# A change to a kernel

A Trainium2 kernel in Tile. Each change is traced through the code before it is run; then its result is given, and at the end why.

## The inputs

From the reference program:

~~~python
kernel_name = 'mk_conv_preact_d1_conv_nchw512_2eafdf'
def setup_inputs(seed: int = 0):
    np.random.seed(seed)
    _w = jnp.asarray
    def _rec_inputs():
        import jax
        import jax.numpy as jnp
        _gk = jax.random.key(seed)
        x = -0.0002928 + 1 * jax.random.normal(jax.random.fold_in(_gk, 1), (8, 512, 32, 32), jnp.float32)
        return x
    x = _rec_inputs()
    def _L0_conv_setup():
        import jax, jax.numpy as jnp
        import numpy as np
        B, C1, C2, N, F, HEADS, E = (8, 512, 512, 2, 32, 4, 0.5)
        C = int(C2 * E)
        HD = C // HEADS
        BN_EPS = 0.001
        def conv2d(x, w, pad):
            return jax.lax.conv_general_dilated(x, w, (1, 1), [(pad, pad), (pad, pad)], dimension_numbers=('NCHW', 'OIHW', 'NCHW'))
        def bn_eval(x, p):
            g, b, m, v = p
            s = (g / jnp.sqrt(v + BN_EPS))[:, None, None]
            return (x - m[:, None, None]) * s + b[:, None, None]
        def cbs(x, w, p, pad):
            return jax.nn.silu(bn_eval(conv2d(x, w, pad), p))
        def bot_attention(x, qkv_w, rw, rh):
            b, c, h, w = x.shape
            hw = h * w
            qkv = conv2d(x, qkv_w, 0).reshape(b, 3, HEADS, HD, hw)
            q, k, v = (qkv[:, 0], qkv[:, 1], qkv[:, 2])
            r = (rw + rh).reshape(1, HEADS, HD, hw)
            logits = jnp.einsum('bhdi,bhdj->bhij', q, k + r) * HD ** (-0.5)
            a = jax.nn.softmax(logits, axis=-1)
            out = jnp.einsum('bhij,bhdj->bhdi', a, v)
            return out.reshape(b, c, h, w)
        key = jax.random.key(seed)
        ks = iter(jax.random.split(key, 32))
        def nrm(shape, s=0.05):
            return jax.random.normal(next(ks), shape, jnp.float32) * s
        def bnp(cc):
            return jnp.stack([1.0 + 0.1 * jax.random.normal(next(ks), (cc,), jnp.float32), 0.1 * jax.random.normal(next(ks), (cc,), jnp.float32), 0.1 * jax.random.normal(next(ks), (cc,), jnp.float32), 0.5 + jax.random.uniform(next(ks), (cc,), jnp.float32)])
        return {'x': jax.random.normal(next(ks), (B, C1, F, F), jnp.float32), 'cv1_w': nrm((2 * C, C1, 1, 1)), 'cv1_bn': bnp(2 * C), 'cv2_w': nrm((C2, (2 + N) * C, 1, 1)), 'cv2_bn': bnp(C2), 'm_cv1_w': nrm((N, C, C, 3, 3)), 'm_cv1_bn': jnp.stack([bnp(C) for _ in range(N)]), 'm_qkv_w': nrm((N, 3 * C, C, 1, 1)), 'm_rw': jax.random.normal(next(ks), (N, 1, HEADS, HD, 1, F), jnp.float32), 'm_rh': jax.random.normal(next(ks), (N, 1, HEADS, HD, F, 1), jnp.float32), 'm_cv2_w': nrm((N, C, C, 1, 1)), 'm_cv2_bn': jnp.stack([bnp(C) for _ in range(N)])}
    _L0_conv_all = _L0_conv_setup()
    _L0_conv_in = {k: v for k, v in _L0_conv_all.items() if k in ('cv1_w', 'cv1_bn', 'cv2_w', 'cv2_bn', 'm_cv1_w', 'm_cv1_bn', 'm_qkv_w', 'm_rw', 'm_rh', 'm_cv2_w', 'm_cv2_bn', )}
    del _L0_conv_all
    return {
        "x": x,
        "L0_conv_cv1_w": _L0_conv_in["cv1_w"],
        "L0_conv_cv1_bn": _L0_conv_in["cv1_bn"],
        "L0_conv_cv2_w": _L0_conv_in["cv2_w"],
        "L0_conv_cv2_bn": _L0_conv_in["cv2_bn"],
        "L0_conv_m_cv1_w": _L0_conv_in["m_cv1_w"],
        "L0_conv_m_cv1_bn": _L0_conv_in["m_cv1_bn"],
        "L0_conv_m_qkv_w": _L0_conv_in["m_qkv_w"],
        "L0_conv_m_rw": _L0_conv_in["m_rw"],
        "L0_conv_m_rh": _L0_conv_in["m_rh"],
        "L0_conv_m_cv2_w": _L0_conv_in["m_cv2_w"],
        "L0_conv_m_cv2_bn": _L0_conv_in["m_cv2_bn"],
    }
~~~

## The kernel

This version passes the check below. Parts that the changes do not touch are left out, as marked.

~~~python
from contextlib import ExitStack
from types import SimpleNamespace
import concourse.bass as bass
import concourse.tile as tile
from concourse import mybir
from concourse._compat import with_exitstack
from concourse.bass import ts
from concourse.masks import make_identity
F32 = mybir.dt.float32
I32 = mybir.dt.int32
AF = mybir.ActivationFunctionType
ALU = mybir.AluOpType
AX = mybir.AxisListType
PSUM = bass.MemoryType.PSUM
PE = mybir.EngineType.PE
P = 128
BN_EPS = 1e-3
GN_EPS = 1e-5
GROUP = 16
HD = 64
SUM_MAX, SUM_MIN = 1e18, 1e-18
@with_exitstack
# ... lines 23 to 38 left out
):
    nc = tc.nc
    B, C1, HW = x.shape
    C2 = out.shape[1]
    N, C = m_cv1_w.shape[:2]
    F = m_rw.shape[2]
    NX = C1 // P
    NM = C // P
    NO = C2 // P
    NJ = HW // P
    HALF = 512
    NH = HW // HALF
    ROWS = HALF // F
    SCALE = HD**-0.5
    NPOS = 6
    NT = F // 4
    const = ctx.enter_context(tc.tile_pool(name="const", bufs=1))
    fast = ctx.enter_context(ExitStack())
    act = fast.enter_context(tc.tile_pool(name="act", bufs=1))
    def load_x(pool, b, c, bufs):
        xt = pool.tile([P, HW], F32, tag="x", name="x", bufs=bufs)
        src = x[b, ts(c, P), :] if isinstance(b, int) else x[bass.ds(b, 1), ts(c, P), :][0]
        nc.sync.dma_start(xt, src)
        return xt
    xs = [load_x(act, 0, c, NX) for c in range(NX)]
    def ring(shape, name):
        return const.tile(shape, F32, tag="u", name=name, bufs=4)
    def load_w1():
        w = ring([P, NX, 2 * C], "w1")
        nc.sync.dma_start(w, cv1_w.rearrange("(k p) o -> p k o", p=P))
        return w
    def load_w2():
        nk = (2 + N) * NM // 2
        ws = [ring([P, nk, C2], f"w2_{i}") for i in range(2)]
        for i, w in enumerate(ws):
            nc.sync.dma_start(w, cv2_w[ts(i, nk * P), :].rearrange("(k p) o -> p k o", p=P))
        return ws
    w1 = load_w1()
    bn_chunks = []
    def bn_slot(src, n):
        at = len(bn_chunks)
        for c in range(n):
            bn_chunks.append(src[ts(c, P), :])
        return at
    bn_cv1 = bn_slot(cv1_bn, NX)
    bn_m1 = [bn_slot(m_cv1_bn[n], NM) for n in range(N)]
    bn_m2 = [bn_slot(m_cv2_bn[n], NM) for n in range(N)]
    bn_cv2 = bn_slot(cv2_bn, NO)
    NBN = len(bn_chunks)
    bnp = const.tile([P, NBN, 4], F32, name="bnp")
    for i, src in enumerate(bn_chunks):
        nc.gpsimd.dma_start(bnp[:, i, :], src)
    qkv_sb = const.tile([P, N, NM, 3 * C], F32, name="qkv_sb")
    m2_sb = const.tile([P, N, NM, C], F32, name="m2_sb")
    rw_sb = const.tile([P, N, NM, F], F32, name="rw_sb")
    rh_sb = const.tile([P, N, NM, F], F32, name="rh_sb")
    def load_bottleneck(n):
        nc.sync.dma_start(qkv_sb[:, n], m_qkv_w[n].rearrange("(k p) o -> p k o", p=P))
        nc.sync.dma_start(rw_sb[:, n], m_rw[n].rearrange("(k p) f -> p k f", p=P))
        nc.sync.dma_start(rh_sb[:, n], m_rh[n].rearrange("(k p) f -> p k f", p=P))
        nc.sync.dma_start(m2_sb[:, n], m_cv2_w[n].rearrange("(k p) o -> p k o", p=P))
    ident = const.tile([P, P], F32, name="ident")
    make_identity(nc, ident)
    ones = const.tile([P, HD], F32, name="ones")
    nc.gpsimd.memset(ones, 1.0)
    gmat = const.tile([P, P // GROUP, GROUP], F32, name="gmat")
# ... lines 105 to 114 left out
    mhalf = const.tile([P, max(NBN, NX)], F32, name="mhalf")
    nc.gpsimd.memset(mhalf, -0.5)
    ypad = []
    for n in range(N + 1):
        yp = const.tile([P, NM, F + 2, F], F32, name=f"ypad{n}")
        for c in range(NM):
            nc.gpsimd.memset(yp[:, c, 0, :], 0.0)
            nc.gpsimd.memset(yp[:, c, F + 1, :], 0.0)
        ypad.append(yp)
    sh = const.tile([P, NBN], F32, name="sh")
    bh = const.tile([P, NBN], F32, name="bh")
    rstd = const.tile([P, NBN], F32, name="rstd")
    nc.vector.tensor_scalar(rstd, bnp[:, :, 3], BN_EPS, None, ALU.add)
    nc.gpsimd.tensor_tensor(rstd, rstd, mhalf[:, :NBN], ALU.pow)
    nc.vector.scalar_tensor_tensor(sh, bnp[:, :, 0], 0.5, rstd, ALU.mult, ALU.mult)
    nc.vector.tensor_tensor(bh, bnp[:, :, 2], sh, ALU.mult)
    nc.vector.scalar_tensor_tensor(bh, bnp[:, :, 1], 0.5, bh, ALU.mult, ALU.subtract)
    for at in bn_m1:
        nc.vector.tensor_scalar(sh[:, at : at + NM], sh[:, at : at + NM], 1 / 24, None, ALU.mult)
    u_dram = [
        [[tc.dram_tile([P, NPOS, 3, P], F32, name=f"u{n}{oc}{k}") for k in range(NM)] for oc in range(NM)]
        for n in range(N)
    ]
    def make_u(n, oc, k):
        raw = act.tile([P, 9, P], F32, tag="pt", name="raw", bufs=3)
        nc.sync.dma_start(raw, m_cv1_w[n, ts(k, P), :, ts(oc, P)])
        g0, g1, g2 = (raw[:, 3 * r : 3 * r + 3, :] for r in range(3))
        u = ring([P, NPOS, 3, P], "u_new")
        tmp = act.tile([P, 3, 3, P], F32, tag="wt", name="u_tmp", bufs=1)
        even, odd, wide = tmp[:, 0], tmp[:, 1], tmp[:, 2]
        nc.scalar.mul(u[:, 0], g0, 6.0)
        nc.scalar.mul(u[:, 5], g2, 24.0)
        nc.scalar.mul(odd, g1, -4.0)
        nc.vector.tensor_tensor(even, g0, g2, ALU.add)
        nc.vector.scalar_tensor_tensor(u[:, 1], even, -4.0, odd, ALU.mult, ALU.add)
        nc.vector.scalar_tensor_tensor(u[:, 2], even, -4.0, odd, ALU.mult, ALU.subtract)
        nc.vector.scalar_tensor_tensor(wide, g2, 4.0, g0, ALU.mult, ALU.add)
        nc.vector.scalar_tensor_tensor(u[:, 3], g1, 2.0, wide, ALU.mult, ALU.add)
        nc.vector.scalar_tensor_tensor(u[:, 4], g1, -2.0, wide, ALU.mult, ALU.add)
        nc.gpsimd.dma_start(u_dram[n][oc][k], u)
        return u
    def load_u(n, oc, k):
        u = ring([P, NPOS, 3, P], "u")
        nc.sync.dma_start(u, u_dram[n][oc][k])
        return u
    NSUM = B * N * NM * NH
    QP = 2 * HALF // P
    sums_all = const.tile([P, NSUM, QP], F32, name="sums_all")
    def img(ap):
        return ap.rearrange("p (h w) -> p h w", w=F)
    def inner(yp, c, half):
        return yp[:, c, 1 + half * ROWS : 1 + (half + 1) * ROWS, :].rearrange("p h w -> p (h w)")
    def stages(act, small, ps_big, ps_av, n_pt):
        def silu_parts(ps, k):
            h = act.tile([P, HALF], F32, tag="h", name="h", bufs=2)
            t = act.tile([P, HALF], F32, tag="t", name="t", bufs=2)
            nc.scalar.activation(h, ps, AF.Identity, scale=sh[:, k : k + 1], bias=bh[:, k : k + 1])
            nc.scalar.activation(t, h, AF.Tanh)
            return h, t
        def silu(dst, ps, k):
            h, t = silu_parts(ps, k)
            nc.vector.scalar_tensor_tensor(dst, t, 1.0, h, ALU.add, ALU.mult)
        def conv1x1(w_of, rhs_of, nk, ks=None, ps=None):
            if ps is None:
                ps = ps_big.tile([P, NH, HALF], F32, tag="big", name="ps")
            for k in range(nk) if ks is None else ks:
                for half in range(NH):
                    nc.tensor.matmul(
                        ps[:, half, :], w_of(k), rhs_of(k, half), start=(k == 0), stop=(k == nk - 1)
                    )
            return ps
        def rows_in(yp, k):
            v = act.tile([P, NPOS, NT, F + 2], F32, tag="pt", name="v_in", bufs=n_pt)
            nc.gpsimd.memset(v[:, :, :, 0:1], 0.0)
            nc.gpsimd.memset(v[:, :, :, F + 1 : F + 2], 0.0)
            tmp = act.tile([P, 3, NT, 2, F], F32, tag="wt", name="w_tmp", bufs=1)
            y = yp[:, k]
            def rows(a, n=1, step=1):
                return bass.AP(
                    tensor=y.tensor, offset=y[:, a : a + 1, :].offset,
                    ap=[y.ap[0], [4 * F, NT], [step * F, n], [1, F]],
                )
            def flat(ap):
                return ap.rearrange("p t a w -> p t (a w)")
            ba, ec, g = tmp[:, 0], tmp[:, 1], tmp[:, 2]
            nc.vector.scalar_tensor_tensor(
                flat(ba), flat(rows(1, 2)), -4.0, flat(rows(3, 2)), ALU.mult, ALU.add
            )
            nc.vector.tensor_tensor(flat(ec), flat(rows(3, 2)), flat(rows(1, 2)), ALU.subtract)
            nc.vector.tensor_tensor(g, rows(0, 2, 5), rows(2, 2), ALU.subtract)
            def to(pos):
                return v[:, pos, :, 1 : F + 1]
            stt, tt = nc.vector.scalar_tensor_tensor, nc.vector.tensor_tensor
            b_, a_, e_, c_, g0, g1 = ba[:, :, 0], ba[:, :, 1], ec[:, :, 0], ec[:, :, 1], g[:, :, 0], g[:, :, 1]
            tt(to(1), a_, b_, ALU.add)
            tt(to(2), a_, b_, ALU.subtract)
            stt(to(3), e_, 2.0, c_, ALU.mult, ALU.add)
            stt(to(4), e_, -2.0, c_, ALU.mult, ALU.add)
            stt(to(0), g0, 4.0, c_, ALU.mult, ALU.add)
            stt(to(5), e_, -4.0, g1, ALU.mult, ALU.add)
            return v
        def rows_out(dst, mid, end):
            m24 = act.tile([P, 2, NT * F], F32, tag="rs", name="m24", bufs=2)
            nc.scalar.copy(m24, mid[:, 1::2, :])
            sd = act.tile([P, 2, 2, NT * F], F32, tag="acc", name="sd", bufs=2)
            nc.vector.tensor_tensor(sd[:, :, 0], mid[:, 0::2, :], m24, ALU.add)
            nc.vector.tensor_tensor(sd[:, :, 1], mid[:, 0::2, :], m24, ALU.subtract)
            s_, d_, big_s, big_d = sd[:, 0, 0], sd[:, 0, 1], sd[:, 1, 0], sd[:, 1, 1]
            ends = act.tile([P, 2, NT * F], F32, tag="rs", name="ends", bufs=2)
            nc.vector.tensor_tensor(ends, end, sd[:, 0], ALU.add)
            def to(r):
                return dst.rearrange("p (t r w) -> p t r w", r=4, w=F)[:, :, r, :]
            def tiles(ap):
                return ap.rearrange("p (t w) -> p t w", w=F)
            stt = nc.vector.scalar_tensor_tensor
            nc.vector.tensor_tensor(to(0), tiles(ends[:, 0]), tiles(big_s), ALU.add)
            stt(to(1), tiles(big_d), 2.0, tiles(d_), ALU.mult, ALU.add)
            stt(to(2), tiles(big_s), 4.0, tiles(s_), ALU.mult, ALU.add)
            stt(to(3), tiles(big_d), 8.0, tiles(ends[:, 1]), ALU.mult, ALU.add)
        def gn_stats(mv, c, xt):
            st = small.tile([P, NH, 6], F32, tag="st", name="st")
            for half in range(NH):
                nc.vector.bn_stats(st[:, half, :], xt[:, ts(half, HALF)])
            nc.vector.bn_aggr(mv[:, c, :], st.rearrange("p a b -> p (a b)"))
        def gn_mean(mv):
            ps = ps_big.tile([P, NX], F32, tag="big", name="gm_ps")
            nc.tensor.matmul(ps, gmat, mv[:, :, 0], start=True, stop=True)
            gm = small.tile([P, NX], F32, tag="gm", name="gm")
            dev = small.tile([P, NX], F32, tag="dev", name="dev")
            nc.vector.tensor_copy(gm, ps)
            nc.vector.tensor_tensor(dev, mv[:, :, 0], gm, ALU.subtract)
            nc.vector.tensor_tensor(dev, dev, dev, ALU.mult)
            nc.vector.tensor_tensor(dev, dev, mv[:, :, 1], ALU.add)
            return gm, dev
        def gn_rstd(dev):
            ps = ps_big.tile([P, NX], F32, tag="big", name="gv_ps")
            nc.tensor.matmul(ps, gmat, dev, start=True, stop=True)
            gr = small.tile([P, NX], F32, tag="gr", name="gr")
            nc.vector.tensor_scalar(gr, ps, GN_EPS, None, ALU.add)
            nc.gpsimd.tensor_tensor(gr, gr, mhalf[:, :NX], ALU.pow)
            return gr
        def group_norm(xts):
            mv = small.tile([P, NX, 2], F32, tag="mv", name="mv", bufs=2)
            def stats(cs):
                for c in cs:
                    gn_stats(mv, c, xts[c])
            def apply(cs, gm, gr):
                for c in cs:
                    last = nc.vector.tensor_scalar(
                        xts[c], xts[c], gm[:, c : c + 1], gr[:, c : c + 1], ALU.subtract, ALU.mult
                    )
                return last
            stats(range(NX // 2))
            yield
            stats(range(NX // 2, NX))
            gm, dev = gn_mean(mv)
            yield
            gr = gn_rstd(dev)
            apply(range(NX // 2), gm, gr)
            yield
            yield apply(range(NX // 2, NX), gm, gr)
        def project(n, z):
            q = act.tile([P, NM, HW], F32, tag="q", name="q")
            kr = act.tile([P, NM, HW], F32, tag="k", name="kr")
            vT = act.tile([P, NJ, C], F32, tag="v", name="vT")
# ... lines 280 to 296 left out
            for j0 in range(0, NJ, per):
                ps = ps_big.tile([P, per, C], F32, tag="big", name="v_ps")
# ... lines 299 to 309 left out
        def attention_fast(n, z, at, behind):
            q, kr, vT = project(n, z)
            ao = act.tile([P, NM, HW], F32, tag="z", name="ao")
            groups = [(c, half) for c in range(NM) for half in range(NH)]
            steps = [(g, j) for g in range(len(groups)) for j in range(NJ)]
            PAIR = 2
            pairs = [steps[i : i + PAIR] for i in range(0, len(steps), PAIR)]
            pts, accs, avs = {}, {}, {}
            def logits(pair):
                g, j0 = pair[0]
                c, half = groups[g]
                pt = act.tile([P, PAIR, 2, HALF], F32, tag="pt", name="pt", bufs=n_pt)
                pts[pair[0]] = pt
                for i, (_, j) in enumerate(pair):
                    ps = ps_big.tile([P, 2, HALF], F32, tag="big", name="l_ps")
# ... lines 325 to 333 left out
                if j0 == 0:
                    accs[g] = act.tile([P, 2, HALF], F32, tag="acc", name="acc", bufs=2)
# ... lines 336 to 339 left out
            def times_v(pair):
# ... lines 341 to 343 left out
                if j0 == 0:
                    avs[g] = ps_av.tile([P, 2, HALF], F32, tag="av", name="av_ps")
# ... lines 346 to 359 left out
            def sums(g):
                ps = ps_big.tile([P, 2, HALF], F32, tag="big", name="s_ps")
# ... lines 362 to 370 left out
                rows = [act.tile([P, HALF], F32, tag=t, name="s_row", bufs=2) for t in ("h", "t")]
# ... lines 372 to 376 left out
            def total(g, s_dram):
                cs = small.tile([P, 2, QP], F32, tag="cs", name="cs", bufs=2)
                nc.sync.dma_start(cs, s_dram.rearrange("k h (i r) -> (h i) k r", r=QP))
                nc.vector.tensor_tensor(sums_all[:, at + g, :], cs[:, 0], cs[:, 1], ALU.add)
                return sums_all[:, at + g, :]
            def spread(g, s_dram):
                rs = act.tile([P, HALF], F32, tag="rs", name="rs", bufs=2)
                rc = small.tile([P, QP], F32, tag="rc", name="rc", bufs=2)
                nc.vector.reciprocal(rc, total(g, s_dram))
                r_dram = tc.dram_tile([2, HALF], F32, name=f"r_dram{at + g}")
                nc.sync.dma_start(r_dram.rearrange("h (i r) -> (h i) r", r=QP), rc)
                for hd in range(2):
                    nc.sync.dma_start(
                        rs[hd * HD : (hd + 1) * HD, :], r_dram[hd : hd + 1, :].to_broadcast([HD, HALF])
                    )
                return rs
            def scale(g, rs):
                c, half = groups[g]
                dst = ao[:, c, ts(half, HALF)]
                nc.vector.tensor_tensor(dst, dst, rs, ALU.mult)
            NQ = NJ // PAIR
# ... lines 398 to 422 left out
            rs = act.tile([P, HALF], F32, tag="rs", name="rs", bufs=2)
# ... lines 424 to 427 left out
        def attention_general(n, z):
            IB = 256
            NIB = HW // IB
            NIC = IB // P
            q, kr, vT = project(n, z)
            ao = act.tile([P, NM, HW], F32, tag="z", name="ao")
            for c in range(NM):
                for ib in range(NIB):
                    sums = small.tile([P, NIC, 2], F32, tag="sums", name="sums")
                    pts = [act.tile([P, NJ, IB], F32, tag="pt", name="gpt", bufs=n_pt) for _ in range(2)]
                    for ic in range(NIC):
                        i0 = ib * IB + ic * P
                        for hd in range(2):
                            r = slice(hd * HD, (hd + 1) * HD)
                            ps = ps_big.tile([P, NH, HALF], F32, tag="big", name="l_ps")
                            for half in range(NH):
                                nc.tensor.matmul(
                                    ps[:, half, :], q[r, c, i0 : i0 + P], kr[r, c, ts(half, HALF)],
                                    start=True, stop=True,
                                )
                            nm = small.tile([P, 1], F32, tag="nm", name="nm")
                            flat = ps.rearrange("p a b -> p (a b)")
                            nc.vector.tensor_reduce(nm, flat, AX.X, ALU.max, negate=True)
                            nc.vector.tensor_scalar(nm, nm, SCALE, None, ALU.mult)
                            e = act.tile([P, HW], F32, tag="e", name="e", bufs=1)
                            nc.scalar.activation(
                                e, flat, AF.Exp, bias=nm, scale=SCALE, accum_out=sums[:, ic, hd : hd + 1]
                            )
                            for g in range(0, NJ, 4):
                                tp = ps_av.tile([P, 4, P], F32, tag="av", name="tp")
                                for j in range(4):
                                    nc.tensor.transpose(tp[:, j, :], e[:, ts(g + j, P)], ident)
                                nc.vector.tensor_copy(pts[hd][:, g : g + 4, ts(ic, P)], tp)
                    ri = small.tile([P, NIC, 2], F32, tag="ri", name="ri")
                    nc.vector.reciprocal(ri, sums)
                    rb = small.tile([P, NIC, 2, HD], F32, tag="rb", name="rb", bufs=2)
                    nc.gpsimd.tensor_copy(rb, ri.unsqueeze(3).to_broadcast([P, NIC, 2, HD]))
                    ps = ps_av.tile([P, 2, IB], F32, tag="av", name="av_ps")
                    for ic in range(NIC):
                        nc.tensor.matmul(
                            ps[:, 1, ts(ic, P)], rb[:, ic].rearrange("p a b -> p (a b)"), ident,
                            start=True, stop=True,
                        )
                    for hd in range(2):
                        for j in range(NJ):
                            o = c * P + hd * HD
                            nc.tensor.matmul(
                                ps[hd * HD : (hd + 1) * HD, 0, :], vT[:, j, o : o + HD], pts[hd][:, j, :],
                                start=(j == 0), stop=(j == NJ - 1),
                            )
                    rs = small.tile([P, IB], F32, tag="rs", name="rs", bufs=2)
                    nc.scalar.copy(rs, ps[:, 1, :])
                    nc.vector.tensor_tensor(ao[:, c, ts(ib, IB)], ps[:, 0, :], rs, ALU.mult)
            return ao
        def cv1(w, xts, y0, y1, ocs):
            for oc in ocs:
                ps = conv1x1(lambda k: w[:, k, ts(oc, P)], lambda k, half: xts[k][:, ts(half, HALF)], NX)
                for half in range(NH):
                    dst = y0[:, oc, ts(half, HALF)] if oc < NM else inner(y1, oc - NM, half)
                    silu(dst, ps[:, half, :], bn_cv1 + oc)
        def conv3x3(n, vs, u_of):
            z = act.tile([P, NM, HW], F32, tag="z", name="z")
            for oc in range(NM):
                us = [u_of(oc, k) for k in range(NM)]
                mid = ps_big.tile([P, 4, NT * F], F32, tag="big", name="c3_mid")
                if oc % 2 == 0:
                    end = ps_av.tile([P, 2, NT * F], F32, tag="av", name="c3_end")
                else:
                    end = ps_big.tile([P, 2, NT * F], F32, tag="big", name="c3_end")
                for pos in (1, 2, 3, 4, 0, 5):
                    dst = mid[:, pos - 1, :] if 0 < pos < 5 else end[:, pos // 5, :]
                    for i in range(NM * 3):
                        k, dx = divmod(i, 3)
                        nc.tensor.matmul(
                            dst, us[k][:, pos, dx, :], vs[k][:, pos, :, dx : dx + F],
                            start=(i == 0), stop=(i == NM * 3 - 1),
                        )
                rows_out(z[:, oc, :], mid, end)
                k = bn_m1[n] + oc
                for half in range(NH):
                    part = z[:, oc, ts(half, HALF)]
                    t = act.tile([P, HALF], F32, tag="t", name="t", bufs=2)
                    nc.scalar.activation(t, part, AF.Tanh, scale=sh[:, k : k + 1], bias=bh[:, k : k + 1])
                    nc.vector.tensor_scalar(
                        part, part, sh[:, k : k + 1], bh[:, k : k + 1], ALU.mult, ALU.add
                    )
                    nc.vector.scalar_tensor_tensor(part, t, 1.0, part, ALU.add, ALU.mult)
            return z
        def m2(n, ao, yi, dst_of):
            pss = [ps_big.tile([P, NH, HALF], F32, tag="big", name="m2_ps") for _ in range(NM)]
            for half in range(NH):
                for oc in range(NM):
                    for k in range(NM):
                        nc.tensor.matmul(
                            pss[oc][:, half, :], m2_sb[:, n, k, ts(oc, P)], ao[:, k, ts(half, HALF)],
                            start=(k == 0), stop=(k == NM - 1),
                        )
            for half in range(NH):
                for oc in range(NM):
                    h, t = silu_parts(pss[oc][:, half, :], bn_m2[n] + oc)
                    nc.vector.scalar_tensor_tensor(t, t, 1.0, h, ALU.add, ALU.mult)
                    last = nc.vector.tensor_tensor(dst_of(oc, half), t, inner(yi, oc, half), ALU.add)
            return last
        def cv2_products(w2, ys, oc, ks, ps=None):
            def cat(k, half):
                part, c = divmod(k, NM)
                if part in (1, 2):
                    return inner(ys[part], c, half)
                return ys[part][:, c, ts(half, HALF)]
            nk = (2 + N) * NM
            return conv1x1(lambda k: w2[2 * k // nk][:, k % (nk // 2), ts(oc, P)], cat, nk, ks, ps)
        def cv2(b, w2, ys, begun=None):
            def rows_of(dram, oc, half):
                if isinstance(b, int):
                    return dram[b, ts(oc, P), ts(half, HALF)]
                return dram[bass.ds(b, 1), ts(oc, P), ts(half, HALF)][0]
            def residual(oc, half):
                t = act.tile([P, HALF], F32, tag="xr", name="x_res", bufs=2)
                nc.gpsimd.dma_start(t, rows_of(x, oc, half))
                return t
            pieces = [(oc, half) for oc in range(NO) for half in range(NH)]
            res = [residual(*pieces[0]), residual(*pieces[1])]
            for i, (oc, half) in enumerate(pieces):
                if half == 0:
                    ks = range((2 + N) * NM)
                    if i == 0 and begun is not None:
                        ps = cv2_products(w2, ys, oc, ks[-NM:], begun)
                    else:
                        ps = cv2_products(w2, ys, oc, ks)
                h, t = silu_parts(ps[:, half, :], bn_cv2 + oc)
                nc.vector.scalar_tensor_tensor(t, t, 1.0, h, ALU.add, ALU.mult)
                nc.vector.tensor_tensor(t, t, res.pop(0), ALU.add)
                q = nc.sync if isinstance(b, int) and i + 2 >= len(pieces) and b == B - 1 else nc.gpsimd
                q.dma_start(rows_of(out, oc, half), t)
                if i + 2 < len(pieces):
                    res.append(residual(*pieces[i + 2]))
        return SimpleNamespace(**locals())
    small = fast.enter_context(tc.tile_pool(name="small", bufs=4))
    ps_big = fast.enter_context(tc.tile_pool(name="ps_big", bufs=3, space=PSUM))
    ps_av = fast.enter_context(tc.tile_pool(name="ps_av", bufs=1, space=PSUM))
    s = stages(act, small, ps_big, ps_av, 3)
    def new_y0():
        return act.tile([P, NM, HW], F32, tag="y0", name="y0", bufs=2)
    Y0S, Y1S = range(NM), range(NM, 2 * NM)
    with tc.issue_after([*s.group_norm(xs)][-1].ins):
        us = {(0, 0): make_u(0, 0, 0), (0, 1): make_u(0, 0, 1), (1, 0): make_u(0, 1, 0)}
    y0 = new_y0()
    s.cv1(w1, xs, y0, ypad[0], [*Y1S, *Y0S])
    vs = [s.rows_in(ypad[0], k) for k in range(NM)]
    load_bottleneck(0)
    nxt = None
    for b in range(B):
        more = b + 1 < B
        get_u = make_u if b == 0 else load_u
        y1, y1n, y2 = ypad[b % 2], ypad[(b + 1) % 2], ypad[N]
        def u_of(n):
            def of(oc, k):
                return us.pop((oc, k)) if (oc, k) in us else get_u(n, oc, k)
            return of
        z = s.conv3x3(0, vs, u_of(0))
        if b == 0:
            load_bottleneck(1)
        if more:
            xs = [load_x(act, b + 1, c, NX) for c in range(NX)]
        norm = s.group_norm(xs) if more else iter(())
        wanted = [(0, 0), (0, 1), (1, 0)]
        def ahead():
            nonlocal w1
            if more and len(wanted) == 3:
                w1 = load_w1()
            next(norm, None)
            if wanted:
                at = wanted.pop(0)
                us[at] = get_u(1, *at)
        def first():
            nonlocal nxt
            if more:
                nxt = new_y0()
                s.cv1(w1, xs, nxt, y1n, Y1S[: NM // 2])
        def second():
            if more:
                s.cv1(w1, xs, nxt, y1n, Y1S[NM // 2 :])
        NG = NM * NH
        ao, check = s.attention_fast(0, z, b * N * NM * NH, {**{g: ahead for g in range(NG)}, NG: first, NG + 1: second})
        last = s.m2(0, ao, y1, lambda oc, half: inner(y2, oc, half))
        if more:
            s.cv1(w1, xs, nxt, y1n, Y0S)
        vs = [s.rows_in(y2, k) for k in range(NM)]
        with tc.issue_after(last.ins):
            check()
        z = s.conv3x3(1, vs, u_of(1))
        w2 = begun = None
        def ahead():
            nonlocal w2
            w2 = load_w2()
            if more:
                for k in range(NM):
                    us[0, k] = load_u(0, 0, k)
        def first():
            nonlocal begun
            begun = s.cv2_products(w2, (y0, y1, y2), 0, range(N * NM))
        def second():
            s.cv2_products(w2, (y0, y1, y2), 0, range(N * NM, (1 + N) * NM), begun)
        ao, check = s.attention_fast(1, z, (b * N + 1) * NM * NH, {1: ahead, NG: first, NG + 1: second})
        ylast = act.tile([P, NM, HW], F32, tag="v", name="ylast")
        last = s.m2(1, ao, y2, lambda oc, half: ylast[:, oc, ts(half, HALF)])
        with tc.issue_after(last.ins):
            check()
            if more:
                vs = [s.rows_in(y1n, k) for k in range(NM)]
        s.cv2(b, w2, (y0, y1, y2, ylast), begun)
        y0 = nxt
    ends = const.tile([P, 2], F32, name="ends")
    flat_sums = sums_all.rearrange("p a b -> p (a b)")
    nc.vector.tensor_reduce(ends[:, 0:1], flat_sums, AX.X, ALU.max)
    nc.vector.tensor_reduce(ends[:, 1:2], flat_sums, AX.X, ALU.min)
    good = const.tile([P, 1], F32, name="good")
    nc.vector.tensor_scalar(ends[:, 0:1], ends[:, 0:1], SUM_MAX, None, ALU.is_lt)
    nc.vector.tensor_scalar(ends[:, 1:2], ends[:, 1:2], SUM_MIN, None, ALU.is_gt)
    nc.vector.tensor_tensor(good, ends[:, 0:1], ends[:, 1:2], ALU.mult)
    g_ps = ps_av.tile([1, 1], F32, tag="av", name="g_ps")
    nc.tensor.matmul(g_ps, good, ones[:, 0:1], start=True, stop=True)
    n_good = const.tile([1, 1], I32, name="n_good")
    nc.vector.tensor_copy(n_good, g_ps)
    fast.close()
    held = nc.values_load(n_good[0:1, 0:1])
    with tc.If(held < P):
        with ExitStack() as gs:
            g_act = gs.enter_context(tc.tile_pool(name="g_act", bufs=1))
            g_small = gs.enter_context(tc.tile_pool(name="g_small", bufs=4))
            g_big = gs.enter_context(tc.tile_pool(name="g_big", bufs=2, space=PSUM))
            g_av = gs.enter_context(tc.tile_pool(name="g_av", bufs=2, space=PSUM))
            g = stages(g_act, g_small, g_big, g_av, 2)
            with tc.For_i(0, B, 1) as b:
                xts = [load_x(g_act, b, c, NX) for c in range(NX)]
                for _ in g.group_norm(xts):
                    pass
                g_y0 = g_act.tile([P, NM, HW], F32, tag="y0", name="y0")
                g.cv1(load_w1(), xts, g_y0, ypad[0], range(2 * NM))
                yi = ypad[0]
                for n in range(N):
                    vs = [g.rows_in(yi, k) for k in range(NM)]
                    ao = g.attention_general(n, g.conv3x3(n, vs, lambda oc, k: load_u(n, oc, k)))
                    if n + 1 < N:
                        g.m2(n, ao, yi, lambda oc, half: inner(ypad[N], oc, half))
                        yi = ypad[N]
                g_last = g_act.tile([P, NM, HW], F32, tag="v", name="ylast")
                g.m2(N - 1, ao, yi, lambda oc, half: g_last[:, oc, ts(half, HALF)])
                g.cv2(b, load_w2(), (g_y0, ypad[0], ypad[N], g_last))
_ORDER = [
    "x", "cv1_w", "cv1_bn", "cv2_w", "cv2_bn", "m_cv1_w", "m_cv1_bn", "m_qkv_w", "m_rw", "m_rh",
# ... lines 679 to 683 left out
    b, c1, f, _ = a["x"].shape
# ... lines 685 to 698 left out
def kernel(**inputs):
    import concourse.bacc as bacc
    from concourse.bass_utils import run_bass_kernel_spmd
    shape = tuple(inputs["x"].shape)
# ... lines 703 to 705 left out
    for name in _ORDER:
        a = laid[name]
        arrays[f"in_{name}_dram"] = a
        args.append(
            nc.dram_tensor(f"in_{name}_dram", a.shape, mybir.dt.from_np(a.dtype), kind="ExternalInput").ap()
        )
    flat = (shape[0], shape[1], shape[2] * shape[3])
    args.append(nc.dram_tensor("out_0_dram", flat, F32, kind="ExternalOutput").ap())
# ... lines 714 to 718 left out
~~~

## The check

Each version is built for the chip and then run in the instruction-level simulator with its race detector on. The run must end, and the outputs must be finite and agree with the reference within bounds. A version can fail by a data race, a semaphore race, a deadlock, NaN or inf, wrong values, a read of memory that it has not written, or a refusal by the build. The simulator fills memory that was never written with NaN and refuses most reads of bytes that still belong to an earlier tile. Tile gives a tile its slot at its first write; tiles of one tag take their slots in the order in which the code first writes them, while other ready work may be reordered; a deadlock over slots is found when the kernel is built.

## Change 1, to the kernel above

~~~diff
--- before.py
+++ after.py
@@ -50,8 +50,9 @@
     NH = HW // HALF
     ROWS = HALF // F
     SCALE = HD**-0.5
-    NPOS = 6
-    NT = F // 4
+    NT, NW = F // 4, F // 2
+    PAIRS = 3
+    NC = 4
     const = ctx.enter_context(tc.tile_pool(name="const", bufs=1))
     fast = ctx.enter_context(ExitStack())
     act = fast.enter_context(tc.tile_pool(name="act", bufs=1))
@@ -62,7 +63,7 @@
         return xt
     xs = [load_x(act, 0, c, NX) for c in range(NX)]
     def ring(shape, name):
-        return const.tile(shape, F32, tag="u", name=name, bufs=4)
+        return const.tile(shape, F32, tag="u", name=name, bufs=5)
     def load_w1():
         w = ring([P, NX, 2 * C], "w1")
         nc.sync.dma_start(w, cv1_w.rearrange("(k p) o -> p k o", p=P))
@@ -130,32 +131,44 @@
     nc.vector.tensor_tensor(bh, bnp[:, :, 2], sh, ALU.mult)
     nc.vector.scalar_tensor_tensor(bh, bnp[:, :, 1], 0.5, bh, ALU.mult, ALU.subtract)
     for at in bn_m1:
-        nc.vector.tensor_scalar(sh[:, at : at + NM], sh[:, at : at + NM], 1 / 24, None, ALU.mult)
+        nc.vector.tensor_scalar(sh[:, at : at + NM], sh[:, at : at + NM], 1 / 48, None, ALU.mult)
     u_dram = [
-        [[tc.dram_tile([P, NPOS, 3, P], F32, name=f"u{n}{oc}{k}") for k in range(NM)] for oc in range(NM)]
+        [[tc.dram_tile([P, NM, 2, NC, P], F32, name=f"u{n}{oc}{i}") for i in range(PAIRS)] for oc in range(NM)]
         for n in range(N)
     ]
-    def make_u(n, oc, k):
+    def new_u(name):
+        return ring([P, NM, 2, NC, P], name)
+    def make_u(n, oc, k, us):
         raw = act.tile([P, 9, P], F32, tag="pt", name="raw", bufs=3)
         nc.sync.dma_start(raw, m_cv1_w[n, ts(k, P), :, ts(oc, P)])
         g0, g1, g2 = (raw[:, 3 * r : 3 * r + 3, :] for r in range(3))
-        u = ring([P, NPOS, 3, P], "u_new")
-        tmp = act.tile([P, 3, 3, P], F32, tag="wt", name="u_tmp", bufs=1)
+        rows = act.tile([P, 6, 3, P], F32, tag="z", name="u_rows", bufs=1)
+        tmp = act.tile([P, 3, 3, P], F32, tag="k", name="u_tmp", bufs=1)
         even, odd, wide = tmp[:, 0], tmp[:, 1], tmp[:, 2]
-        nc.scalar.mul(u[:, 0], g0, 6.0)
-        nc.scalar.mul(u[:, 5], g2, 24.0)
+        stt, tt = nc.vector.scalar_tensor_tensor, nc.vector.tensor_tensor
+        nc.scalar.mul(rows[:, 4], g0, 6.0)
+        nc.scalar.mul(rows[:, 5], g2, 24.0)
         nc.scalar.mul(odd, g1, -4.0)
-        nc.vector.tensor_tensor(even, g0, g2, ALU.add)
-        nc.vector.scalar_tensor_tensor(u[:, 1], even, -4.0, odd, ALU.mult, ALU.add)
-        nc.vector.scalar_tensor_tensor(u[:, 2], even, -4.0, odd, ALU.mult, ALU.subtract)
-        nc.vector.scalar_tensor_tensor(wide, g2, 4.0, g0, ALU.mult, ALU.add)
-        nc.vector.scalar_tensor_tensor(u[:, 3], g1, 2.0, wide, ALU.mult, ALU.add)
-        nc.vector.scalar_tensor_tensor(u[:, 4], g1, -2.0, wide, ALU.mult, ALU.add)
-        nc.gpsimd.dma_start(u_dram[n][oc][k], u)
-        return u
-    def load_u(n, oc, k):
-        u = ring([P, NPOS, 3, P], "u")
-        nc.sync.dma_start(u, u_dram[n][oc][k])
+        tt(even, g0, g2, ALU.add)
+        stt(rows[:, 0], even, -4.0, odd, ALU.mult, ALU.add)
+        stt(rows[:, 1], even, -4.0, odd, ALU.mult, ALU.subtract)
+        stt(wide, g2, 4.0, g0, ALU.mult, ALU.add)
+        stt(rows[:, 2], g1, 2.0, wide, ALU.mult, ALU.add)
+        stt(rows[:, 3], g1, -2.0, wide, ALU.mult, ALU.add)
+        for i in range(PAIRS):
+            c0, c1, c2 = (rows[:, 2 * i : 2 * i + 2, c, :] for c in range(3))
+            u = us[i][:, k]
+            both = tmp[:, i, 0:2, :]
+            tt(both, c0, c2, ALU.add)
+            tt(u[:, :, 1, :], both, c1, ALU.add)
+            tt(u[:, :, 2, :], both, c1, ALU.subtract)
+            nc.scalar.mul(u[:, :, 0, :], c0, 2.0)
+            nc.scalar.mul(u[:, :, 3, :], c2, 2.0)
+            if k == NM - 1:
+                nc.gpsimd.dma_start(u_dram[n][oc][i], us[i])
+    def load_u(n, oc, i):
+        u = new_u("u")
+        nc.sync.dma_start(u, u_dram[n][oc][i])
         return u
     NSUM = B * N * NM * NH
     QP = 2 * HALF // P
@@ -183,54 +196,77 @@
                         ps[:, half, :], w_of(k), rhs_of(k, half), start=(k == 0), stop=(k == nk - 1)
                     )
             return ps
-        def rows_in(yp, k):
-            v = act.tile([P, NPOS, NT, F + 2], F32, tag="pt", name="v_in", bufs=n_pt)
-            nc.gpsimd.memset(v[:, :, :, 0:1], 0.0)
-            nc.gpsimd.memset(v[:, :, :, F + 1 : F + 2], 0.0)
-            tmp = act.tile([P, 3, NT, 2, F], F32, tag="wt", name="w_tmp", bufs=1)
-            y = yp[:, k]
-            def rows(a, n=1, step=1):
-                return bass.AP(
-                    tensor=y.tensor, offset=y[:, a : a + 1, :].offset,
-                    ap=[y.ap[0], [4 * F, NT], [step * F, n], [1, F]],
-                )
-            def flat(ap):
-                return ap.rearrange("p t a w -> p t (a w)")
-            ba, ec, g = tmp[:, 0], tmp[:, 1], tmp[:, 2]
-            nc.vector.scalar_tensor_tensor(
-                flat(ba), flat(rows(1, 2)), -4.0, flat(rows(3, 2)), ALU.mult, ALU.add
-            )
-            nc.vector.tensor_tensor(flat(ec), flat(rows(3, 2)), flat(rows(1, 2)), ALU.subtract)
-            nc.vector.tensor_tensor(g, rows(0, 2, 5), rows(2, 2), ALU.subtract)
-            def to(pos):
-                return v[:, pos, :, 1 : F + 1]
+        def tiles_in(yp):
             stt, tt = nc.vector.scalar_tensor_tensor, nc.vector.tensor_tensor
-            b_, a_, e_, c_, g0, g1 = ba[:, :, 0], ba[:, :, 1], ec[:, :, 0], ec[:, :, 1], g[:, :, 0], g[:, :, 1]
-            tt(to(1), a_, b_, ALU.add)
-            tt(to(2), a_, b_, ALU.subtract)
-            stt(to(3), e_, 2.0, c_, ALU.mult, ALU.add)
-            stt(to(4), e_, -2.0, c_, ALU.mult, ALU.add)
-            stt(to(0), g0, 4.0, c_, ALU.mult, ALU.add)
-            stt(to(5), e_, -4.0, g1, ALU.mult, ALU.add)
-            return v
-        def rows_out(dst, mid, end):
-            m24 = act.tile([P, 2, NT * F], F32, tag="rs", name="m24", bufs=2)
-            nc.scalar.copy(m24, mid[:, 1::2, :])
-            sd = act.tile([P, 2, 2, NT * F], F32, tag="acc", name="sd", bufs=2)
-            nc.vector.tensor_tensor(sd[:, :, 0], mid[:, 0::2, :], m24, ALU.add)
-            nc.vector.tensor_tensor(sd[:, :, 1], mid[:, 0::2, :], m24, ALU.subtract)
+            vs, ecs = [], []
+            for i in range(PAIRS):
+                v_all = act.tile([P, NM, 2, NC, NT * NW], F32, tag="pt", name="v_in", bufs=n_pt)
+                for k in range(NM):
+                    y = yp[:, k]
+                    def rows(a, n=1, step=1):
+                        return bass.AP(
+                            tensor=y.tensor, offset=y[:, a : a + 1, :].offset,
+                            ap=[y.ap[0], [4 * F, NT], [step * F, n], [1, F]],
+                        )
+                    def flat(ap):
+                        return ap.rearrange("p t a w -> p t (a w)")
+                    def tmp(tag):
+                        return act.tile([P, NT, 2, F], F32, tag=tag, name="w_tmp", bufs=2)
+                    e = act.tile([P, 2, NT, F + 2], F32, tag="acc", name="w_rows", bufs=2)
+                    nc.gpsimd.memset(e[:, :, :, 0:1], 0.0)
+                    nc.gpsimd.memset(e[:, :, :, F + 1 : F + 2], 0.0)
+                    to = [e[:, r, :, 1 : F + 1] for r in range(2)]
+                    if i == 0:
+                        ba = tmp("rs")
+                        stt(flat(ba), flat(rows(1, 2)), -4.0, flat(rows(3, 2)), ALU.mult, ALU.add)
+                        tt(to[0], ba[:, :, 1], ba[:, :, 0], ALU.add)
+                        tt(to[1], ba[:, :, 1], ba[:, :, 0], ALU.subtract)
+                    elif i == 1:
+                        ec = tmp("wt")
+                        ecs.append(ec)
+                        tt(flat(ec), flat(rows(3, 2)), flat(rows(1, 2)), ALU.subtract)
+                        stt(to[0], ec[:, :, 0], 2.0, ec[:, :, 1], ALU.mult, ALU.add)
+                        stt(to[1], ec[:, :, 0], -2.0, ec[:, :, 1], ALU.mult, ALU.add)
+                    else:
+                        ec, g = ecs[k], tmp("rs")
+                        tt(g, rows(0, 2, 5), rows(2, 2), ALU.subtract)
+                        stt(to[0], g[:, :, 0], 4.0, ec[:, :, 1], ALU.mult, ALU.add)
+                        stt(to[1], ec[:, :, 0], -4.0, g[:, :, 1], ALU.mult, ALU.add)
+                    v = v_all[:, k].rearrange("p r c (t j) -> p r t j c", j=NW)
+                    def pairs_of(a):
+                        return e[:, :, :, a : a + F].rearrange("p r t (j b) -> p r t j b", b=2)
+                    mid = pairs_of(1)
+                    tt(v[..., 1], mid[..., 0], mid[..., 1], ALU.add)
+                    tt(v[..., 2], mid[..., 1], mid[..., 0], ALU.subtract)
+                    tt(v[..., 0::3], pairs_of(0), pairs_of(2), ALU.subtract)
+                vs.append(v_all)
+            return vs
+        def columns_out(r, ps):
+            m2 = act.tile([P, 2, NT * NW], F32, tag="h", name="m2", bufs=2)
+            nc.scalar.copy(m2, ps[:, :, 2, :])
+            nc.vector.tensor_tensor(r[:, :, 0], ps[:, :, 1, :], m2, ALU.add)
+            nc.vector.tensor_tensor(r[:, :, 1], ps[:, :, 1, :], m2, ALU.subtract)
+            nc.vector.tensor_tensor(r[:, :, 0], ps[:, :, 0, :], r[:, :, 0], ALU.add)
+            nc.vector.scalar_tensor_tensor(r[:, :, 1], ps[:, :, 3, :], -1.0, r[:, :, 1], ALU.mult, ALU.add)
+        def rows_out(dst, r12, r34, ends):
+            sd = act.tile([P, 2, 2, 2, NT * NW], F32, tag="acc", name="sd", bufs=2)
             s_, d_, big_s, big_d = sd[:, 0, 0], sd[:, 0, 1], sd[:, 1, 0], sd[:, 1, 1]
-            ends = act.tile([P, 2, NT * F], F32, tag="rs", name="ends", bufs=2)
-            nc.vector.tensor_tensor(ends, end, sd[:, 0], ALU.add)
+            stt, tt = nc.vector.scalar_tensor_tensor, nc.vector.tensor_tensor
+            def tiles(ap):
+                return ap.rearrange("p o (t j) -> p o t j", j=NW)
             def to(r):
-                return dst.rearrange("p (t r w) -> p t r w", r=4, w=F)[:, :, r, :]
-            def tiles(ap):
-                return ap.rearrange("p (t w) -> p t w", w=F)
-            stt = nc.vector.scalar_tensor_tensor
-            nc.vector.tensor_tensor(to(0), tiles(ends[:, 0]), tiles(big_s), ALU.add)
-            stt(to(1), tiles(big_d), 2.0, tiles(d_), ALU.mult, ALU.add)
-            stt(to(2), tiles(big_s), 4.0, tiles(s_), ALU.mult, ALU.add)
-            stt(to(3), tiles(big_d), 8.0, tiles(ends[:, 1]), ALU.mult, ALU.add)
+                return dst.rearrange("p (t r j o) -> p r o t j", r=4, j=NW, o=2)[:, r]
+            def first():
+                for i, rr in enumerate((r12, r34)):
+                    tt(sd[:, i, 0], rr[:, 0], rr[:, 1], ALU.add)
+                    tt(sd[:, i, 1], rr[:, 0], rr[:, 1], ALU.subtract)
+                stt(to(1), tiles(big_d), 2.0, tiles(d_), ALU.mult, ALU.add)
+                stt(to(2), tiles(big_s), 4.0, tiles(s_), ALU.mult, ALU.add)
+            def last():
+                tt(ends, ends, sd[:, 0], ALU.add)
+                tt(to(0), tiles(ends[:, 0]), tiles(big_s), ALU.add)
+                stt(to(3), tiles(big_d), 8.0, tiles(ends[:, 1]), ALU.mult, ALU.add)
+            return first, last
         def gn_stats(mv, c, xt):
             st = small.tile([P, NH, 6], F32, tag="st", name="st")
             for half in range(NH):
@@ -488,30 +524,27 @@
         def conv3x3(n, vs, u_of):
             z = act.tile([P, NM, HW], F32, tag="z", name="z")
             for oc in range(NM):
-                us = [u_of(oc, k) for k in range(NM)]
-                mid = ps_big.tile([P, 4, NT * F], F32, tag="big", name="c3_mid")
-                if oc % 2 == 0:
-                    end = ps_av.tile([P, 2, NT * F], F32, tag="av", name="c3_end")
-                else:
-                    end = ps_big.tile([P, 2, NT * F], F32, tag="big", name="c3_end")
-                for pos in (1, 2, 3, 4, 0, 5):
-                    dst = mid[:, pos - 1, :] if 0 < pos < 5 else end[:, pos // 5, :]
-                    for i in range(NM * 3):
-                        k, dx = divmod(i, 3)
-                        nc.tensor.matmul(
-                            dst, us[k][:, pos, dx, :], vs[k][:, pos, :, dx : dx + F],
-                            start=(i == 0), stop=(i == NM * 3 - 1),
-                        )
-                rows_out(z[:, oc, :], mid, end)
-                k = bn_m1[n] + oc
+                us = u_of(oc)
+                r = act.tile([P, 2, 2, 2, NT * NW], F32, tag="acc", name="r_mid", bufs=2)
+                ends = act.tile([P, 2, 2, NT * NW], F32, tag="rs", name="r_ends", bufs=2)
+                rs = (r[:, 0], r[:, 1], ends)
+                first, last = rows_out(z[:, oc, :], *rs)
+                for i in range(PAIRS):
+                    ps = ps_big.tile([P, 2, NC, NT * NW], F32, tag="big", name="c3_ps")
+                    for row in range(2):
+                        for col in range(NC):
+                            for k in range(NM):
+                                nc.tensor.matmul(
+                                    ps[:, row, col, :], us[i][:, k, row, col, :], vs[i][:, k, row, col, :],
+                                    start=(k == 0), stop=(k == NM - 1),
+                                )
+                    columns_out(rs[i], ps)
+                    if i == 1:
+                        first()
+                last()
                 for half in range(NH):
                     part = z[:, oc, ts(half, HALF)]
-                    t = act.tile([P, HALF], F32, tag="t", name="t", bufs=2)
-                    nc.scalar.activation(t, part, AF.Tanh, scale=sh[:, k : k + 1], bias=bh[:, k : k + 1])
-                    nc.vector.tensor_scalar(
-                        part, part, sh[:, k : k + 1], bh[:, k : k + 1], ALU.mult, ALU.add
-                    )
-                    nc.vector.scalar_tensor_tensor(part, t, 1.0, part, ALU.add, ALU.mult)
+                    silu(part, part, bn_m1[n] + oc)
             return z
         def m2(n, ao, yi, dst_of):
             pss = [ps_big.tile([P, NH, HALF], F32, tag="big", name="m2_ps") for _ in range(NM)]
@@ -569,20 +602,27 @@
     def new_y0():
         return act.tile([P, NM, HW], F32, tag="y0", name="y0", bufs=2)
     Y0S, Y1S = range(NM), range(NM, 2 * NM)
+    us = {}
+    def make_all(n, oc):
+        for i in range(PAIRS):
+            us[oc, i] = new_u("u_new")
+        for k in range(NM):
+            make_u(n, oc, k, [us[oc, i] for i in range(PAIRS)])
     with tc.issue_after([*s.group_norm(xs)][-1].ins):
-        us = {(0, 0): make_u(0, 0, 0), (0, 1): make_u(0, 0, 1), (1, 0): make_u(0, 1, 0)}
+        make_all(0, 0)
     y0 = new_y0()
     s.cv1(w1, xs, y0, ypad[0], [*Y1S, *Y0S])
-    vs = [s.rows_in(ypad[0], k) for k in range(NM)]
+    vs = s.tiles_in(ypad[0])
     load_bottleneck(0)
     nxt = None
     for b in range(B):
         more = b + 1 < B
-        get_u = make_u if b == 0 else load_u
         y1, y1n, y2 = ypad[b % 2], ypad[(b + 1) % 2], ypad[N]
         def u_of(n):
-            def of(oc, k):
-                return us.pop((oc, k)) if (oc, k) in us else get_u(n, oc, k)
+            def of(oc):
+                if b == 0 and (oc, 0) not in us:
+                    make_all(n, oc)
+                return [us.pop((oc, i)) if (oc, i) in us else load_u(n, oc, i) for i in range(PAIRS)]
             return of
         z = s.conv3x3(0, vs, u_of(0))
         if b == 0:
@@ -590,15 +630,21 @@
         if more:
             xs = [load_x(act, b + 1, c, NX) for c in range(NX)]
         norm = s.group_norm(xs) if more else iter(())
-        wanted = [(0, 0), (0, 1), (1, 0)]
+        groups = iter(range(NM * NH))
         def ahead():
             nonlocal w1
-            if more and len(wanted) == 3:
-                w1 = load_w1()
+            g = next(groups)
             next(norm, None)
-            if wanted:
-                at = wanted.pop(0)
-                us[at] = get_u(1, *at)
+            if g == 0:
+                if more:
+                    w1 = load_w1()
+                for at in ((0, 0), (0, 1), (0, 2), (1, 0)):
+                    if b > 0:
+                        us[at] = load_u(1, *at)
+                    elif at[0] == 0:
+                        us[at] = new_u("u_new")
+            if b == 0 and g < NM:
+                make_u(1, 0, g, [us[0, i] for i in range(PAIRS)])
         def first():
             nonlocal nxt
             if more:
@@ -612,7 +658,7 @@
         last = s.m2(0, ao, y1, lambda oc, half: inner(y2, oc, half))
         if more:
             s.cv1(w1, xs, nxt, y1n, Y0S)
-        vs = [s.rows_in(y2, k) for k in range(NM)]
+        vs = s.tiles_in(y2)
         with tc.issue_after(last.ins):
             check()
         z = s.conv3x3(1, vs, u_of(1))
@@ -621,8 +667,8 @@
             nonlocal w2
             w2 = load_w2()
             if more:
-                for k in range(NM):
-                    us[0, k] = load_u(0, 0, k)
+                for i in range(PAIRS):
+                    us[0, i] = load_u(0, 0, i)
         def first():
             nonlocal begun
             begun = s.cv2_products(w2, (y0, y1, y2), 0, range(N * NM))
@@ -634,7 +680,7 @@
         with tc.issue_after(last.ins):
             check()
             if more:
-                vs = [s.rows_in(y1n, k) for k in range(NM)]
+                vs = s.tiles_in(y1n)
         s.cv2(b, w2, (y0, y1, y2, ylast), begun)
         y0 = nxt
     ends = const.tile([P, 2], F32, name="ends")
@@ -657,7 +703,7 @@
             g_small = gs.enter_context(tc.tile_pool(name="g_small", bufs=4))
             g_big = gs.enter_context(tc.tile_pool(name="g_big", bufs=2, space=PSUM))
             g_av = gs.enter_context(tc.tile_pool(name="g_av", bufs=2, space=PSUM))
-            g = stages(g_act, g_small, g_big, g_av, 2)
+            g = stages(g_act, g_small, g_big, g_av, 3)
             with tc.For_i(0, B, 1) as b:
                 xts = [load_x(g_act, b, c, NX) for c in range(NX)]
                 for _ in g.group_norm(xts):
@@ -666,8 +712,8 @@
                 g.cv1(load_w1(), xts, g_y0, ypad[0], range(2 * NM))
                 yi = ypad[0]
                 for n in range(N):
-                    vs = [g.rows_in(yi, k) for k in range(NM)]
-                    ao = g.attention_general(n, g.conv3x3(n, vs, lambda oc, k: load_u(n, oc, k)))
+                    z = g.conv3x3(n, g.tiles_in(yi), lambda oc: [load_u(n, oc, i) for i in range(PAIRS)])
+                    ao = g.attention_general(n, z)
                     if n + 1 < N:
                         g.m2(n, ao, yi, lambda oc, half: inner(ypad[N], oc, half))
                         yi = ypad[N]
~~~

### Trace

1. The hunks, in order.
 - Constants: `NPOS` goes; `NW=16`, `PAIRS=3` and `NC=4` arrive.
 - Ring tag "u": 4 to 5 slots.
 - `sh` scale: 1/24 becomes 1/48.
 - `u_dram` becomes one tile per (n, oc, pair).
 - `make_u`: fills three tiles; `u_rows` uses tag "z" and `u_tmp` tag "k", both bufs=1.
 - `tiles_in`: replaces `rows_in`; tags "pt", "acc", "rs", "wt".
 - `columns_out` and the new `rows_out`: tags "h" and "acc".
 - `conv3x3`: PSUM `c3_ps` on tag "big"; tags "z", "acc", "rs".
 - Main loop: `make_all`, `u_of(oc)`, a new `ahead`, and reloads per pair.
 - General path: `n_pt` 3, with `load_u` per pair.

2. Arithmetic. For columns, d0..d3 are e[2j..2j+3]. `mid = pairs_of(1)` gives d1 and d2, so c=1 is d1+d2 and c=2 is d2-d1. `v[..., 0::3]` from `pairs_of(0)` minus `pairs_of(2)` gives d0-d2 and d1-d3. The weights are 2c0, c0+c2+c1, c0+c2-c1 and 2c2, twice the usual set. Outputs are m0+m1+m2 and m1-m2-m3, as `columns_out` forms them with `-1.0`. The factor 2 is taken out by 1/48. The row pairs are (1,2), (3,4), (0,5) in both weights (`rows[:, 4]` is g0·6, `rows[:, 5]` is g2·24) and data. The values agree.

3. The tail. `silu(part, part, k)` computes h = sh·z + bh, then tanh(h), then (t+1)·h into part. The former code computed the same thing. Both activations finish reading before the final write, through tracked dependences on `h` and `t`.

4. PSUM. `c3_ps` holds 2·4·128·4 = 4096 bytes, two banks, with each row filling exactly one. Three "big" slots make 6 banks and "av" makes 2, so 8 in all. Does `start` for col 1 damage col 0? The Trainium skill's PSUM page says that it clears bits over the bank, not data. Col 0's group has already had its k=1 matmul when col 1 starts, so nothing later accumulates there. This closes.

5. SBUF, bytes per partition. Ring: 5·8192 = 40960 against 4·9216 = 36864, +4096. "wt": 2·2048 against 6144, -2048. "z": 9216 against 8192, +1024. Net +3072.
 - Printed const: 40960 ring, 12288 qkv, 4096 m2, 1024 rw/rh, 26112 ypad, 2048 sums, about 1800 for the rest, near 88300.
 - act: x 16384, pt 24576, wt 4096, y0 16384, z 9216, q/k/v 24576, h and t 8192, rs 4096, acc 8192, xr 4096, total 119808.
 - With about 1 KiB of small tiles this is near 209100, against about 208 KiB. It fits by under 4 KiB on printed lines. Lines 105-114 are partly unseen, so a small doubt stays.

6. Access patterns. `v[..., 0::3]` has steps r 512, t 16, j 1, c 384. Here t and j merge, leaving three free dims. The `e` operands merge to two. The `stt` into `to(1)` has o step 1, t step 128, j step 2, which is three free dims that cannot merge. The skill names three 3-D patterns for tensor_tensor and does not give the count for scalar_tensor_tensor. The passing code wrapped the operands of its first `stt` in `rows_in` in `flat`, which hints at a tighter limit but does not settle it. This stays a possible refusal.

7. Ring slots at the start. `w1` takes one and `make_all(0, 0)` takes three, so 4 of 5 are used. After `cv1`, w1's slot is free, so 2 are free. For oc=1 of the first convolution, `make_all(0, 1)` needs three: two at once, and the third when `us[0]` of oc=0 is released after its matmuls and its DMA to `u_dram`. Nothing about the ring itself stops here.

8. Tag "z" in the prologue. `u_rows` for k=0, then for k=1, each uses the single slot. Its last readers are the tt and mul instructions of the same `make_u`, so it is released. When conv3x3(0) starts, the slot is free.

9. Tag "z" inside conv3x3(0, ...) at b=0. `z = act.tile([P, NM, HW], F32, tag="z", name="z")` comes from a pool with bufs=1. At oc=0, `us = u_of(oc)` pops (0,0), (0,1), (0,2). `first()` at i=1 then writes `to(1)` and `to(2)` in `z[:, 0, :]`, which is z's first write. z now owns the one slot.

10. oc=1. `us` is empty, so `if b == 0 and (oc, 0) not in us: make_all(n, oc)` is taken. `make_u(0, 1, 0, ...)` has `rows = act.tile([P, 6, 3, P], F32, tag="z", name="u_rows", bufs=1)`, first written by `nc.scalar.mul(rows[:, 4], g0, 6.0)`. Which tile holds the slot? z does. When is z released? After its last access, and those include `rows_out(z[:, 1, :], ...)` and `silu` at oc=1, then `project(n, z)`.

11. Can z finish without `u_rows`? Its oc=1 half comes from matmuls reading `us[i][:, k, row, col, :]`. Those tiles are written by `tt(u[:, :, 1, :], both, c1, ALU.add)` and its neighbours, whose inputs include slices of `rows`. The chain is: u_rows(oc=1) waits for z's release, z's release waits for z's oc=1 writes, those wait for the oc=1 matmuls, and those wait for u_rows(oc=1).

12. Could reordering give `u_rows` the slot before z? Tiles of one tag are first written in code order, and z's first write at oc=0 precedes the first `u_rows` write of oc=1. Could oc=1's weights come from elsewhere? Only `make_all(0, 0)` runs before the loop, and the `load_u` branch is not reached for oc=1 because `make_all` fills all three keys first. The old code put its scratch in "wt", apart from z, and prefetched (1, 0). The circle stays closed on every schedule.

13. Remaining places. At b=0, `ahead` calls `make_u(1, 0, g, ...)` during attention, where `kr` holds tag "k" and `ao` uses tag "z". That is a further slot hazard, met later. attention_fast is partly left out, so its exact order is not judged. In `tiles_in`, three "pt" tiles fit n_pt=3. The two "wt" tiles in `ecs` stay live from i=1 to i=2 and fit bufs=2. In the general path `load_u` uses no "z" scratch.

14. Weighing. The forecast is a slot deadlock on tag "z" at b=0, conv3x3(0), oc=1, found when the kernel is built. It follows from printed lines on every schedule. The `stt` pattern of step 6 could be refused earlier, but no stated rule fixes its limit, so it ranks below.

Verdict before the run: it deadlocks (chance of passing: 4 in 100).

### Result

The version was refused by the build.

~~~text
AssertionError: scalar_tensor_tensor: out lowers to [[2048, 128], [1, 2], [128, 8], [2, 16]], which has 3 free dimensions of more than one element; the compiler back end takes at most two besides the partition dimension (contiguous dimensions merge: slice or rearrange the operand so that they do, or issue one scalar_tensor_tensor per outer index) (the compiler back end: "ScalarTensorTensor instruction requires 2D or 3D inputs")
  line 761, in kernel: kernel_body(tc, *args)
  line 627, in kernel_body: z = s.conv3x3(0, vs, u_of(0))
  line 543, in conv3x3: first()
  line 263, in first: stt(to(1), tiles(big_d), 2.0, tiles(d_), ALU.mult, ALU.add)
~~~

## Trying a fix

Step 6 found this: in `to(1)`, `[1, 2], [128, 8], [2, 16]` are o, t and j, three where `scalar_tensor_tensor` takes two; `to(2)` and `to(3)` repeat it. One instruction per o suffices. Steps 9-12's slot circle remains; making all weights before the loop cures it.

~~~diff
--- before.py
+++ after.py
@@ -257,14 +257,17 @@
             def to(r):
                 return dst.rearrange("p (t r j o) -> p r o t j", r=4, j=NW, o=2)[:, r]
+            def each(r, a, factor, c):
+                for o in range(2):
+                    stt(to(r)[:, o], tiles(a)[:, o], factor, tiles(c)[:, o], ALU.mult, ALU.add)
             def first():
                 for i, rr in enumerate((r12, r34)):
                     tt(sd[:, i, 0], rr[:, 0], rr[:, 1], ALU.add)
                     tt(sd[:, i, 1], rr[:, 0], rr[:, 1], ALU.subtract)
-                stt(to(1), tiles(big_d), 2.0, tiles(d_), ALU.mult, ALU.add)
-                stt(to(2), tiles(big_s), 4.0, tiles(s_), ALU.mult, ALU.add)
+                each(1, big_d, 2.0, d_)
+                each(2, big_s, 4.0, s_)
             def last():
                 tt(ends, ends, sd[:, 0], ALU.add)
                 tt(to(0), tiles(ends[:, 0]), tiles(big_s), ALU.add)
-                stt(to(3), tiles(big_d), 8.0, tiles(ends[:, 1]), ALU.mult, ALU.add)
+                each(3, big_d, 8.0, ends[:, 1])
             return first, last
         def gn_stats(mv, c, xt):
@@ -610,5 +613,7 @@
             make_u(n, oc, k, [us[oc, i] for i in range(PAIRS)])
     with tc.issue_after([*s.group_norm(xs)][-1].ins):
-        make_all(0, 0)
+        for at in reversed(range(N * NM)):
+            us.clear()
+            make_all(*divmod(at, NM))
     y0 = new_y0()
     s.cv1(w1, xs, y0, ypad[0], [*Y1S, *Y0S])
@@ -621,6 +626,4 @@
         def u_of(n):
             def of(oc):
-                if b == 0 and (oc, 0) not in us:
-                    make_all(n, oc)
                 return [us.pop((oc, i)) if (oc, i) in us else load_u(n, oc, i) for i in range(PAIRS)]
             return of
@@ -640,10 +643,5 @@
                     w1 = load_w1()
                 for at in ((0, 0), (0, 1), (0, 2), (1, 0)):
-                    if b > 0:
-                        us[at] = load_u(1, *at)
-                    elif at[0] == 0:
-                        us[at] = new_u("u_new")
-            if b == 0 and g < NM:
-                make_u(1, 0, g, [us[0, i] for i in range(PAIRS)])
+                    us[at] = load_u(1, *at)
         def first():
             nonlocal nxt
~~~

Each split output keeps only t and j. In the loop, `u_rows`, `u_tmp` and `raw` would meet live tiles of tags "z", "k" and "pt"; `v_in` alone fills all three "pt" slots. Making weights first removes all three meetings. Twelve ring tiles pass through the four slots beside `w1`, each set released after its stores, except the last, (0, 0). No space is added, but step 5's estimate leaves under 4 KiB, and left-out attention lines remain the main risk. Chance of passing: 77 in 100.

The patched version passed the check.

The run confirms that the patched version builds and ends with right values; it was not run on a chip. The `each` helper cures the refusal. No run tested the hunks on early weights alone, so the slot circle was not seen. They give up the overlap of transforms at `b == 0` with the loop. A slot of its own for `u_rows` takes 9216 bytes and lets tag "z" shrink by 1024; the net 8192 is more than step 5's margin of under 4 KiB, and `raw` would still meet the three live "pt" tiles.

## Why change 1 failed

The rule comes from the message: the limit belongs to `scalar_tensor_tensor` and is counted after contiguous dimensions merge. Before the change `to(r)` kept each row of `w` whole, so its output needed only a dimension for the row tiles and one for the row. Pulling the column parity outward broke that run into a third.

On a chip. The build refuses this version, so no program exists and nothing reaches a chip.

The trace in hindsight. Step 6 counted the dimensions rightly, then left the limit open, and step 14 ranked it below the slot cycle. The passing kernel gave more evidence than step 6 used. Every printed `scalar_tensor_tensor` operand there had at most two free dimensions, through `flat` or slices such as `ec[:, :, 0]`. The three-dimensional `rows(0, 2, 5)` went to `tensor_tensor` and not to `stt`. That contrast points to a limit particular to `scalar_tensor_tensor`.

Step 14 was right that the refusal could come earlier, but its forecast of a deadlock as the result was false. This operand is checked when its instruction is issued, at oc=0, while the slot cycle of steps 9 to 12 needs oc=1 and scheduling. That cycle on tag "z" follows from the printed lines, but no run showed it. The patched version makes all weights before the loop, so it cannot have it. Step 13 counted three "pt" tiles for `n_pt` 3 but missed that `raw` uses the same tag while all three are live.

To carry over. When a rearrange splits an innermost run and moves the split index outward, write each `scalar_tensor_tensor` operand as merged [step, count] pairs and hold it to two free dimensions of more than one element. Judge refusals at instruction issue before slot deadlocks found in scheduling.
